# A change to a kernel

A Trainium2 kernel in raw Bass. Each change is traced through the code before it is run; then its result is given, and at the end why.

## The inputs

From the reference program:

~~~python
kernel_name = 'mk_vit_tower_cls_d1_tok_img256_r4_dd69ae'
~~~

The reference program's inputs, by name, type and shape:

~~~text
x: float32 [16, 3, 64, 64]
cls_tok: float32 [1, 1, 64]
L0_tok_ln1_g: float32 [192]
L0_tok_ln1_b: float32 [192]
L0_tok_W1: float32 [192, 64]
L0_tok_b1: float32 [64]
L0_tok_ln2_g: float32 [64]
L0_tok_ln2_b: float32 [64]
L0_tok_Wp1: float32 [64, 64]
L0_tok_bp1: float32 [64]
L0_tok_lnp_g: float32 [64]
L0_tok_lnp_b: float32 [64]
L0_tok_Wp2: float32 [64, 64]
L0_tok_bp2: float32 [64]
L0_attn_Wq: float32 [64, 64]
L0_attn_Wk: float32 [64, 64]
L0_attn_Wv: float32 [64, 64]
L0_attn_bias_table: float32 [1023, 8]
L0_attn_ln_gamma: float32 [64]
L0_attn_ln_beta: float32 [64]
L0_ffn_attention_mask: float32 [8, 1, 1, 1024]
L0_ffn_wr: float32 [64, 1]
L0_ffn_br: float32 [1]
L0_ffn_w1: float32 [64, 256]
L0_ffn_b1: float32 [256]
L0_ffn_w2: float32 [256, 64]
L0_ffn_b2: float32 [64]
~~~

## The kernel

This version passes the check below. Parts that the changes do not touch are left out, as marked.

~~~python
from contextlib import ExitStack
import numpy as np
import concourse.bass as bass
from concourse import mybir
F32 = mybir.dt.float32
I32 = mybir.dt.int32
ALU = mybir.AluOpType
ACT = mybir.ActivationFunctionType
AX = mybir.AxisListType.X
B, J, E, H, D = 16, 64, 64, 8, 8
NP = B // 2
S = 3 * J + 1
PF = 192
PK = PF // 2
NT = 8
HID = 256
U = S + 2 * J
KEEP = int(0.5 * S) - 1
ROUNDS = (KEEP + 7) // 8
G = 4
GC = 2 * S
BT = (5, 3, 4, 2)
CB = (6, 7, 5, 3)
RB = (0, 1, 4, 2)
UB = ((1, 4), (2, 3))
WB = 0
FB = (6, 7, 5, 0)
# ... lines 28 to 34 stand in the diff
LN_EXP = "natural_log_exp_and_others"
EPS = 1e-5
CONST = [("cent", 128), ("same_head", 128), ("headmask", 8), ("half", 2), ("twice_ident", 64)]
TOKW = [("wp1", 64), ("wp2", 64), ("b1", 1), ("bp1", 1), ("bp2", 1), ("cls", 1), ("g2", 1), ("b2", 1),
        ("g3", 1), ("b3", 1), ("a_gamma", 1), ("a_beta", 1), ("ffn_b2", 1)]
ATTW = [("wp2_bd", 128), ("wq_bd", 128), ("wk_bd", 128), ("wv_bd", 128), ("wv", 64), ("wv_pair", 128)]
FFNW = [("ffn_w1", 256), ("ffn_w2", 128), ("ffn_b1", 2), ("wr_rows", NP * 32)]
def columns(fields):
    at, out = 0, {}
# ... lines 44 to 52 left out
def build(nc, patches_tm, patches_fm, w1_pack, identity, const, tokw, attw, ffnw, toeplitz, table_cls,
          br, out):
    with ExitStack() as ctx:
        def sb(name, *shape):
            return ctx.enter_context(nc.sbuf_tensor(name, list(shape), F32))
        def sem(name):
            return ctx.enter_context(nc.semaphore(name))
        bank = [ctx.enter_context(nc.psum_tensor(f"bank{i}", [128, 512], F32)) for i in range(8)]
# ... lines 61 to 65 left out
        tkw = sb("tkw", 128, columns(TOKW)[1])
        atw = sb("atw", 128, columns(ATTW)[1])
        ffw = sb("ffw", 128, columns(FFNW)[1])
        toep = sb("toep", 128, 4, U)
        tcls = sb("tcls", 128, 2, H)
        br_col = sb("br_col", 128, 1)
        def view(tile, fields, name):
            a, b = columns(fields)[0][name]
            return tile[:, a:b]
        ident, cent, half = idn[:, :], view(cst, CONST, "cent"), view(cst, CONST, "half")
# ... lines 76 to 78 left out
        one = sb("one", 128, 1)
        same = sb("same", 128, 128)
        same_image = same[:, :]
# ... lines 82 to 85 left out
        raw = sb("raw", 128, 2)
        ccol = sb("ccol", 128, 4)
        neg_g3 = sb("neg_g3", 128, 1)
        neg_b3 = sb("neg_b3", 128, 1)
        cap = sb("cap", 128, 1)
# ... lines 91 to 93 left out
        wp2s = sb("wp2s", 128, 1)
        wp2c_bd = sb("wp2c_bd", 128, 128)
# ... lines 96 to 102 left out
        us = sb("us", 128, 512)
        ys = sb("ys", 128, 512)
        sq = sb("sq", 128, 512)
        rt = sb("rt", 128, 512)
# ... lines 107 to 111 left out
        h1T = sb("h1T", 128, 512)
# ... lines 113 to 115 left out
        xTm = sb("xTm", 128, NP, J)
        csq = sb("csq", 128, 1)
        rsc = sb("rsc", 128, 1)
        xclsT = sb("xclsT", 128, 1)
        qcls = sb("qcls", 128, 1)
        kcls = sb("kcls", 128, 1)
        vcls = sb("vcls", 128, E)
        qcls_m = sb("qcls_m", 128, 128)
        kcls_m = sb("kcls_m", 128, H)
        kT = sb("kT", 128, NP * J)
        q_bd = sb("q_bd", 128, NP, 128)
        k_h = sb("k_h", 128, H, NP * J)
        vT = sb("vT", 128, NP, J)
        vx = sb("vx", 128, NP, 4, 4, 9)
# ... lines 130 to 141 left out
        cq_cc = sb("cq_cc", 128, 1)
# ... lines 143 to 145 left out
        cq_e = sb("cq_e", 128, NP, J)
# ... lines 147 to 149 left out
        cq_den = sb("cq_den", 128, NP)
        cq_r = sb("cq_r", 128, NP)
# ... lines 152 to 158 stand in the diff
        cterm = sb("cterm", 128, 2, H, D)
        tb = sb("tb", 128, 2, B, E)
        zz = sb("zz", 128, G, 2, S)
        zq = sb("zq", 128, G, GC)
        rstd = sb("rstd", 128, G, GC)
        zr = sb("zr", 128, G, 2, S)
# ... lines 165 to 178 left out
        tie = sb("tie", 128, S)
        chosen = sb("chosen", 128, S)
        mw = sb("mw", 128, S)
        yb = zz[:, :, :, :].rearrange("p g a q -> p g (a q)")
        yw = zr[:, :, :, :].rearrange("p g a q -> p g (a q)")
        res = zq
# ... lines 185 to 197 stand in the diff
            cq_s_ready cq_v_ready cq_den_ready cq_n_ready cq_r_ready cq_o_ready s_psum mx0_ready
            mx_ready den_ready rden_ready o_ready bT_psum zz_ready zc_psum hc_psum zq_ready hq_ready
# ... lines 200 to 205 left out
        @block.sync
        def _(sp):
# ... lines 208 to 213 stand in the diff
            sp.dma_start(ffw[:, :], ffnw).then_inc(s["in_ffnw"], 16)
            sp.dma_start(br_col[:, :], br.unsqueeze(0).broadcast_to([128, 1])).then_inc(s["in_br"], 16)
            for i, g in enumerate((0, 2, 1, 3)):
                sp.wait_ge(s["res01_ready" if g < 2 else "res23_ready"], i // 2 + 1)
                sp.dma_start(out[:, g, :], res[:, g, :]).then_inc(s["out_done"], 16)
            sp.wait_ge(s["out_done"], 16 * G)
        @block.gpsimd
        def _(pool):
            pool.memset(eps[:, :], EPS).then_inc(s["set_pool"], 1)
            pool.memset(inv_pf[:, :], 1.0 / PF).then_inc(s["set_pool"], 1)
            pool.memset(one[:, :], 1.0).then_inc(s["set_pool"], 1)
            pool.memset(same[:, :], 0.0).then_inc(s["set_pool"], 1)
            pool.memset(wg_bd[:, :], 0.0).then_inc(s["set_pool"], 1)
            pool.memset(wp2c_bd[:, :], 0.0).then_inc(s["set_pool"], 1)
            pool.wait_ge(s["set_pool"], 6)
            for i in range(2):
                r = slice(64 * i, 64 * i + 64)
# ... lines 231 to 253 stand in the diff
                pool.tensor_scalar(xTm[:, 4 * a:4 * a + 4, :], xT[:, 4 * a:4 * a + 4, :], xclsT[:, 0:1], None,
                                   ALU.subtract).then_inc(s["xTm_ready"], 1)
            pool.wait_ge(s["kT_ready"], 2)
            for h in range(4):
                pool.tensor_scalar(k_h[:, h, 256:512], kT[:, 256:512], view(cst, CONST, "headmask")[:, h:h + 1],
                                   None, ALU.mult).then_inc(s["kh1_ready"], 1)
            pool.wait_ge(s["cfac_ready"], 2)
            pool.wait_ge(s["cls_qkv"], 3)
# ... lines 262 to 285 left out
        def _(act):
# ... lines 287 to 289 left out
            act.dma_start(pfm[:, 1], patches_fm[:, 1]).then_inc(s["in_fm1"], 16)
# ... lines 291 to 293 left out
            cols = (slice(0, 256), slice(256, 512))
            def inverse_std(dst, mid, src, scale, done):
                act.activation(mid, src, ACT.Ln, bias=eps[:, :], scale=scale).then_inc(s["ln_done"], 1)
                lns[0] += 1
# ... lines 298 to 306 stand in the diff
                            "rs1_ready")
            def square2(a):
                act.wait_ge(s["ys_ready"], a + 1)
                act.wait_ge(s["c0_ready"], 1)
                act.activation(sq[:, cols[a]], ys[:, cols[a]], ACT.Square, bias=ccol[:, 0:1])\
                    .then_inc(s["sq2_ready"], 1)
            def square3(a):
                act.wait_ge(s["z_psum"], a + 1)
                act.wait_ge(s["c1_ready"], 1)
                act.activation(sq[:, cols[a]], bank[2 + a][:, 0:256], ACT.Square, bias=ccol[:, 1:2])\
# ... lines 317 to 323 stand in the diff
                inverse_std(rt[:, cols[a]], rt[:, cols[a]], bank[2 + a][:, 0:256], 1.0 / E, "rs2_ready")
            def std3(a):
                act.wait_ge(s["var3_psum"], a + 1)
# ... lines 327 to 362 stand in the diff
                    .then_inc(s["kT_ready"], 1)
                act.wait_ge(s["q_psum"], a + 1)
                act.activation(q_bd[0:64, 4 * a:4 * a + 4, 0:64],
                               bank[QB[a]][0:64, 0:256].rearrange("p (a j) -> p a j", a=4),
                               ACT.Copy, scale=E ** -0.5).then_inc(s["q_ready"], 1)
            def head_keys(a, heads):
                act.wait_ge(s["kT_ready"], a + 1)
                for h in heads:
                    act.activation(k_h[:, h, 256 * a:256 * a + 256], kT[:, 256 * a:256 * a + 256], ACT.Copy,
                                   scale=view(cst, CONST, "headmask")[:, h:h + 1])\
                        .then_inc(s["kh0_ready" if a == 0 else "kh1_ready"], 1)
            def class_scores_out(a):
                act.wait_ge(s["scls_psum"], a + 1)
# ... lines 376 to 381 stand in the diff
                    act.wait_ge(s["eT_psum"], p - 1)
                act.activation(e[:, p % 2, :], e_in[:, p % 2].rearrange("p h k -> p (h k)"), ACT.Exp)\
                    .then_inc(s["e_ready"], 1)
            def table_out(t, g):
                n = 2 * t + g
                rows_t = 128 if t == 0 else J + 1
                act.wait_ge(s["tb_psum"], n + 1)
                act.activation(tb[0:rows_t, t, 8 * g:8 * g + 8, :],
                               bank[5][0:rows_t, :].rearrange("p (a f) -> p a f", a=8), ACT.Copy)\
                    .then_inc(s["tb0_ready"], 1)
# ... lines 392 to 401 left out
            def softmax_part_out(g):
                act.wait_ge(s["pvT_psum"], g + 1)
                act.activation(pvT[:, 2 * g:2 * g + 2, :],
# ... lines 405 to 430 stand in the diff
                if p - 1 in TABLE_AT:
                    table_out(*TABLE[TABLE_AT.index(p - 1)])
                if p == 2:
                    act.wait_ge(s["vt_psum"], 1)
                    act.activation(vT[:, :, :], bank[5][:, :].rearrange("p (a j) -> p a j", a=NP), ACT.Copy)\
# ... lines 436 to 478 left out
            for m in range(PAIRS):
# ... lines 480 to 482 left out
                for t in range(2):
                    act.activation(gl[:, 2 * (m % SLOTS) + t, :], bank[UB[m % 2][t]][:, 0:GC], ACT.Gelu_apprx_tanh,
                                   bias=b1[:, m % 2:m % 2 + 1]).then_inc(s["gl_ready"], 1)
                if m >= 3 and m % 2:
                    ffn_out((m - 3) // 2)
# ... lines 488 to 493 stand in the diff
                    .then_inc(s["gw_ready"], 1)
            dve.wait_ge(s["colmean_ready"], 1)
            dve.tensor_tensor(gwc[:, :, :], gw[:, :, :], bc(bank[0][0:PK, 0:E], 1, 2), ALU.subtract)\
                .then_inc(s["gwc_ready"], 1)
            dve.wait_ge(s["gwc_ready"], 1)
            dve.tensor_reduce(gws[:, :], gwc[:, :, :], AX, ALU.add).then_inc(s["gwc_ready"], 1)
# ... lines 500 to 502 left out
            cols = (slice(0, 256), slice(256, 512))
            b3 = view(tkw, TOKW, "b3")
# ... lines 505 to 508 left out
            dve.tensor_tensor(raw[:, 0:1], bank[1][:, 0:1], view(tkw, TOKW, "b1"), ALU.add)\
                .then_inc(s["raw0_ready"], 1)
            dve.wait_ge(s["wg_ready"], 1)
            dve.wait_ge(s["set_pool"], 5)
            for i in range(2):
                r = slice(64 * i, 64 * i + 64)
                dve.scalar_tensor_tensor(wg_bd[r, r], wgs[r, :].broadcast_to([64, E]), -1.0 / E, wg[r, :],
                                         ALU.mult, ALU.add).then_inc(s["wg_bd_ready"], 1)
            a0 = columns(TOKW)[0]["bp2"][0]
# ... lines 518 to 527 stand in the diff
                dve.tensor_tensor(st_s[:, t], st[:, t, 2], st[:, t, 5], ALU.add).then_inc(s["st_d_ready"], 1)
                dve.wait_ge(s["st_d_ready"], 3 * a + 1)
                dve.tensor_tensor(st_q[:, t], st_d[:, t], st_d[:, t], ALU.mult).then_inc(s["st_d_ready"], 1)
# ... lines 531 to 536 stand in the diff
                dve.tensor_tensor(ys[:, cols[a]], us[:, cols[a]], bank[4 + a][:, 0:256], ALU.mult)\
                    .then_inc(s["ys_ready"], 1)
            def normal2(a):
                dve.wait_ge(s["rs2_ready"], a + 1)
                dve.scalar_tensor_tensor(y2[:, cols[a]], ys[:, cols[a]], ccol[:, 0:1], rt[:, cols[a]],
                                         ALU.add, ALU.mult).then_inc(s["y2_ready"], 1)
            def normal3(a):
                dve.wait_ge(s["rs3_ready"], a + 1)
                dve.scalar_tensor_tensor(zn[:, cols[a]], bank[2 + a][:, 0:256], ccol[:, 1:2], rt[:, cols[a]],
                                         ALU.add, ALU.mult).then_inc(s["zn_ready"], 1)
                dve.wait_ge(s["zn_ready"], a + 1)
                dve.tensor_scalar(zk[:, cols[a]], zn[:, cols[a]], neg_g3[:, :], cap[:, :], ALU.mult, ALU.min)\
                    .then_inc(s["zk_ready"], 1)
                dve.tensor_scalar(zp[:, cols[a]], zn[:, cols[a]], view(tkw, TOKW, "g3"), b3, ALU.mult, ALU.add)\
                    .then_inc(s["zp_ready"], 1)
            def silu(a):
                dve.wait_ge(s["zp_ready"], a + 1)
                dve.wait_ge(s["sig_ready"], a + 1)
                dve.tensor_tensor(h1T[:, cols[a]], zp[:, cols[a]], sg[:, cols[a]], ALU.mult)\
                    .then_inc(s["h1_ready"], 1)
# ... lines 557 to 590 stand in the diff
                r = slice(64 * i, 64 * i + 64)
# ... lines 592 to 616 stand in the diff
                                  bank[QB[a]][64:128, 0:256].rearrange("p (a j) -> p a j", a=4),
                                  E ** -0.5, None, ALU.mult).then_inc(s["q2_ready"], 1)
            def head_keys(a, heads):
                dve.wait_ge(s["kT_ready"], a + 1)
                for h in heads:
                    dve.tensor_scalar(k_h[:, h, 256 * a:256 * a + 256], kT[:, 256 * a:256 * a + 256],
                                      view(cst, CONST, "headmask")[:, h:h + 1], None, ALU.mult)\
                        .then_inc(s["kh0_ready" if a == 0 else "kh1_ready"], 1)
# ... lines 625 to 650 left out
            def softmax_in(p):
                sc = bank[3 + p % 2][:, :].rearrange("p (h k) -> p h k", h=H)
                dve.wait_ge(s["s_psum"], p + 1)
                dve.tensor_reduce(mx0[:, p, :], sc, AX, ALU.max).then_inc(s["mx0_ready"], 1)
                dve.wait_ge(s["mx0_ready"], p + 1)
                dve.tensor_tensor(mx[:, p, :], mx0[:, p, :], s_cls[:, p, :], ALU.max).then_inc(s["mx_ready"], 1)
                dve.wait_ge(s["mx_ready"], p + 1)
                if p >= 2:
                    dve.wait_ge(s["e_ready"], p - 1)
                dve.tensor_tensor(e_in[:, p % 2], sc, bc(mx[:, p, :], 2, J), ALU.subtract)\
                    .then_inc(s["ein_ready"], 1)
# ... lines 662 to 665 left out
            def normalise(g):
# ... lines 667 to 671 left out
                dve.scalar_tensor_tensor(heads(den), heads(ec), 1.0 / 3.0, pv[:, :, 0, :, D], ALU.mult, ALU.add)\
                    .then_inc(s["den_ready"], 1)
# ... lines 674 to 705 stand in the diff
                if p == 4:
                    dve.wait_ge(s["scls_ready"], 2)
                softmax_in(p)
# ... lines 709 to 719 left out
            def add_parts(g):
                dve.wait_ge(s["pvT_ready"], g + 1)
                dve.wait_ge(s["bT_psum"], g + 1)
                src = bank[BT[g]][:, 0:GC].rearrange("p (a q) -> p a q", a=2)
# ... lines 724 to 804 left out
        def _(pe):
            pe.wait_ge(s["set_pool"], 1)
            def keep_busy(free, columns):
                for at in range(0, columns, 128):
                    pe.matmul(bank[free][:, 0:128], eps[:, :].broadcast_to([128, 128]),
                              eps[:, :].broadcast_to([128, 128]), start=True, stop=True)
            def patch_mean():
                pe.wait_ge(s["set_pool"], 2)
                pe.wait_ge(s["gw_ready"], 2)
                for c in range(2):
                    last = pe.matmul(bank[0][0:PK, 0:E], inv_pf[:, :], gw[:, c, :], start=(c == 0), stop=(c == 1))
                last.then_inc(s["colmean_ready"], 1)
            def first_shift_raw():
                for t in range(2):
                    for c in range(2):
                        last = pe.matmul(bank[1][64 * t:64 * t + 64, 0:1], w1[:, c, :],
# ... lines 821 to 829 left out
            def first_shift_mean():
                pe.wait_ge(s["raw0_ready"], 1)
                pe.matmul(bank[1][:, 4:5], same_image, raw[:, 0:1], start=True, stop=True).then_inc(s["c0_psum"], 1)
            def second_shift_raw():
                pe.wait_ge(s["c23_ready"], 1)
                for t in range(2):
                    r = slice(64 * t, 64 * t + 64)
                    last = pe.matmul(bank[0][r, 1:2], view(tkw, TOKW, "wp1")[r, :], view(tkw, TOKW, "b2")[r, :],
                                     start=True, stop=True)
                last.then_inc(s["raw1_psum"], 1)
            def second_shift_mean():
                pe.wait_ge(s["raw1_ready"], 1)
                pe.wait_ge(s["c0_ready"], 1)
                pe.matmul(bank[1][:, 5:6], same_image, raw[:, 1:2], start=True, stop=True).then_inc(s["c1_psum"], 1)
            def class_variance():
                pe.wait_ge(s["csq_ready"], 1)
                pe.wait_ge(s["raw1_ready"], 1)
                pe.matmul(bank[0][:, 8:9], same_image, csq[:, :], start=True, stop=True).then_inc(s["csv_psum"], 1)
            def class_projections():
                pe.wait_ge(s["xclsT_ready"], 1)
                pe.wait_ge(s["c1_ready"], 1)
                pe.wait_ge(s["in_attw"], 16)
                for i, w in enumerate(("wq_bd", "wk_bd")):
                    pe.matmul(bank[1][:, 16 + i:17 + i], view(atw, ATTW, w), xclsT[:, :], start=True, stop=True)
# ... lines 854 to 868 stand in the diff
                for c in range(2):
                    for t in range(2):
                        last = pe.matmul(bank[2 + a][64 * t:64 * t + 64, 0:256], gwf[:, c, :], pfm[:, a, c, t, :],
                                         start=(c == 0), stop=(c == 1))
                last.then_inc(s["u_psum"], 1)
            def spread1(a):
                pe.wait_ge(s["rs1_ready"], a + 1)
                for i in range(2):
                    for t in range(2):
                        k = 4 * a + 2 * i + t
                        last = pe.matmul(bank[4 + a][64 * t:64 * t + 64, 128 * i:128 * i + 128],
                                         rs1[:, k:k + 1].broadcast_to([128, 64]), ident, start=True, stop=True)
                last.then_inc(s["r1_psum"], 1)
            def variance2(a):
                pe.wait_ge(s["us_ready"], a + 1)
                pe.wait_ge(s["sq2_ready"], a + 1)
                pe.matmul(bank[2 + a][:, 0:256], same_image, sq[:, 256 * a:256 * a + 256], start=True, stop=True)\
                    .then_inc(s["var2_psum"], 1)
# ... lines 887 to 891 left out
            def variance3(a):
                pe.wait_ge(s["ys_ready"], a + 1)
                pe.wait_ge(s["sq3_ready"], a + 1)
                pe.matmul(bank[4 + a][:, 0:256], same_image, sq[:, 256 * a:256 * a + 256], start=True, stop=True)\
                    .then_inc(s["var3_psum"], 1)
# ... lines 897 to 957 stand in the diff
                pe.wait_ge(s["q2_ready"], a + 1)
                if a:
                    pe.wait_ge(s["scls_ready"], 1)
                for p in range(4 * a, 4 * a + 4):
# ... lines 962 to 976 stand in the diff
                          start=True, stop=True).then_inc(s["vt_psum"], 1)
                pe.wait_ge(s["kT_ready"], 2)
                pe.wait_ge(s["scls_ready"], 2)
                pe.matmul(bank[2][:, :], qcls_m[:, :], kT[:, :], start=True, stop=True)\
                    .then_inc(s["cq_psum"], 1)
            def scores(p):
                if p >= 2:
                    pe.wait_ge(s["ein_ready"], p - 1)
                pe.matmul(bank[3 + p % 2][:, :], q_bd[:, p, :], k_h[:, :, 64 * p:64 * p + 64],
# ... lines 986 to 991 stand in the diff
                    last = pe.transpose(bank[6 + p % 2][:, 128 * b:128 * b + 128],
                                        e[:, p % 2, 128 * b:128 * b + 128], ident)
                last.then_inc(s["eT_psum"], 1)
            def weigh(p):
                pe.wait_ge(s["eT_ready"], p + 1)
                k = PVB[p // 2]
                for b in range(4):
                    c = 144 * (p % 2) + 36 * b
                    last = pe.matmul(bank[k][:, c:c + 36], eT[:, p % 2, b, :],
                                     vx[:, p, b].rearrange("p a c -> p (a c)"), start=True, stop=True)
                last.then_inc(s["pv_psum"], 1)
            def table(t, g):
# ... lines 1004 to 1008 left out
                for b in range(4):
                    last = pe.matmul(out_v[:, :, :, b, :].rearrange("q a t c -> q (a t) c"),
# ... lines 1011 to 1013 left out
            def table_turn(g):
                if g == 0:
                    pe.wait_ge(s["tb_ready"], 4)
                for a in range(2):
# ... lines 1018 to 1020 left out
                    last = pe.transpose(bank[BT[g]][:, S * a + 128:S * a + S],
# ... lines 1022 to 1024 left out
            def softmax_turn(g):
# ... lines 1026 to 1029 left out
                    pe.wait_ge(s["pvT_ready"], g)
                for p in (2 * g, 2 * g + 1):
# ... lines 1032 to 1047 stand in the diff
                    pe.wait_ge(s["kh1_ready"], 8)
                if p + 2 < NP:
# ... lines 1050 to 1056 stand in the diff
                if p in TABLE_AT:
                    table(*TABLE[TABLE_AT.index(p)])
# ... lines 1059 to 1076 left out
            def centre(name, g):
                if name == "z":
                    pe.wait_ge(s["zz_ready"], 3 * g + 3)
                    src = zz[:, g].rearrange("p a q -> p (a q)")
                else:
                    pe.wait_ge(s["h2_ready"], 3 * g + 3)
                    src = h2[:, g].rearrange("p a q -> p (a q)")
# ... lines 1084 to 1205 left out
    at = np.arange(U)[None, :] + (J - 1) - np.arange(J)[:, None]
    toep = table[at].reshape(J, U, 4, 2).transpose(3, 0, 2, 1).reshape(128, 4, U)
# ... lines 1208 to 1227 left out
~~~

## The check

Each version is built for the chip and then run in the instruction-level simulator with its race detector on. The run must end, and the outputs must be finite and agree with the reference within bounds. A version can fail by a data race, a semaphore race, a deadlock, NaN or inf, wrong values, a read of memory that it has not written, or a refusal by the build. The simulator fills memory that was never written with NaN and refuses most reads of bytes that still belong to an earlier tile.

## Change 1, to the kernel above

~~~diff
--- before.py
+++ after.py
@@ -28,7 +28,8 @@
 MB = (1, 4, 2, 3)
 PAIRS = 2 * G
 SLOTS = 3
-KB, QB = (4, 6), (2, 5)
+KB, QB = (6, 7), (2, 5)
+VR = (2, 7)
 PVB = (0, 1, 2, 0)
 TABLE = [(0, 0), (0, 1), (1, 0), (1, 1)]
 TABLE_AT = (0, 2, 3, 4)
@@ -152,7 +153,6 @@
         cq_v = sb("cq_v", 128, NP, J)
         cq_n = sb("cq_n", 128, NP)
         cq_o = sb("cq_o", 128, NP)
-        fold1 = sb("fold1", 128, 4, S)
         rT = sb("rT", 128, 4, S)
         cfac0 = sb("cfac0", 128, 2, H)
         cfac = sb("cfac", 128, 2, H)
@@ -185,13 +185,13 @@
         names = """
             in_w1 in_tokw in_tm0 in_tm1 in_fm0 in_fm1 in_ident in_const in_attw in_toep in_ffnw in_br
             set_pool gw_ready colmean_ready gwc_ready gwf_ready wg_ready wg_bd_ready wp2s_ready
-            wp2c_ready raw0_psum raw0_ready c0_psum c0_ready c23_psum c23_ready raw1_psum raw1_ready
+            wp2c_ready raw0_psum raw0_ready c0_psum c0_ready c23_psum c23_ready set_dve raw1_psum raw1_ready
             c1_psum c1_ready neg_ready cap_ready csq_ready csv_psum rsc_ready xclsT_ready cls_psum
             cls_qkv qm_ready hbias_ready hbc_ready st_ready st_d_ready st_v_ready ln_done rs1_ready
             u_psum us_ready r1_psum ys_ready sq2_ready var2_psum rs2_ready y2_ready z_psum sq3_ready
             var3_psum rs3_ready zn_ready zk_ready zp_ready e1_ready l1_ready sig_ready h1_ready h_psum
             sq4_ready var4_psum rs4_ready xT_ready hf_psum hb_ready
-            fold1_ready rT_ready xTm_ready kT_ready kh0_ready kh1_ready rsum_psum cfac_ready
+            fold_psum rT_ready xTm_ready kT_ready kh0_ready kh1_ready rsum_psum cfac_ready
             cq_cc_ready cterm_ready tb0_ready tb_ready k_psum q_psum q_ready q2_ready scls_psum
             scls_ready ein_ready eT_psum e_ready tb_psum pv_psum eT_ready ecin_ready ec_ready pvT_psum
             pvT_ready v_psum vx_ready vx2_ready vt_psum vT_ready cq_psum cq_mx cq_in_ready cq_e_ready
@@ -208,6 +208,8 @@
             sp.dma_start(w1p[:, :], w1_pack).then_inc(s["in_w1"], 16)
             sp.dma_start(ptm[:, 0:4, :], patches_tm[:, 0:4, :]).then_inc(s["in_tm0"], 16)
             sp.dma_start(ptm[:, 4:8, :], patches_tm[:, 4:8, :]).then_inc(s["in_tm1"], 16)
+            sp.wait_ge(s["in_tm1"], 16)
+            sp.wait_ge(s["in_fm1"], 16)
             sp.dma_start(atw[:, :], attw).then_inc(s["in_attw"], 16)
             sp.dma_start(toep[:, :, :], toeplitz).then_inc(s["in_toep"], 16)
             sp.dma_start(tcls[:, :, :], table_cls).then_inc(s["in_toep"], 16)
@@ -231,23 +233,14 @@
                 pool.memset(same[r, r], 1.0).then_inc(s["set_pool"], 1)
             pool.wait_ge(s["set_pool"], 8)
             pool.memset(zeros[:, :], 0.0).then_inc(s["set_pool"], 1)
-            pool.memset(q_bd[:, :, :], 0.0).then_inc(s["set_pool"], 1)
-            pool.memset(vx[:, :, :, :, :], 0.0).then_inc(s["set_pool"], 1)
             pool.memset(o[:, :, :, :, :, :].rearrange("p a t b h d -> p (a t b h d)"), 0.0)\
                 .then_inc(s["set_pool"], 1)
-            pool.wait_ge(s["set_pool"], 12)
+            pool.wait_ge(s["set_pool"], 10)
+            pool.wait_ge(s["set_dve"], 1)
             for h in range(2):
                 pool.memset(vx[64 * h:64 * h + 64, :, :, h::2, 8:9].rearrange("p a b c d -> p (a b) (c d)"),
                             1.0).then_inc(s["set_pool"], 1)
-            pool.wait_ge(s["set_pool"], 14)
-            pool.wait_ge(s["in_toep"], 32)
-            pool.tensor_tensor(fold1[:, :, :], toep[:, :, 0:S], toep[:, :, J:J + S], ALU.add)\
-                .then_inc(s["fold1_ready"], 1)
-            pool.wait_ge(s["fold1_ready"], 1)
-            pool.tensor_tensor(rT[:, :, 0:S - 1], fold1[:, :, 1:S], toep[:, :, 2 * J + 1:2 * J + S], ALU.add)\
-                .then_inc(s["rT_ready"], 1)
-            pool.tensor_tensor(rT[:, :, S - 1:S], fold1[:, :, 0:1], toep[:, :, 2 * J:2 * J + 1], ALU.add)\
-                .then_inc(s["rT_ready"], 1)
+            pool.wait_ge(s["set_pool"], 12)
             pool.wait_ge(s["xclsT_ready"], 1)
             for a in range(2):
                 pool.wait_ge(s["xT_ready"], a + 1)
@@ -298,9 +291,6 @@
                 act.wait_ge(s["ln_done"], lns[0])
                 return act.activation(dst, mid, ACT.Exp, scale=-0.5).then_inc(s[done], 1)
             act.wait_ge(s["set_pool"], 1)
-            def first_out(a):
-                act.wait_ge(s["u_psum"], a + 1)
-                act.activation(us[:, cols[a]], bank[2 + a][:, 0:256], ACT.Copy).then_inc(s["us_ready"], 1)
             def patch_std(a):
                 act.wait_ge(s["st_v_ready"], a + 1)
                 inverse_std(rs1[:, 4 * a:4 * a + 4], lnv[:, 4 * a:4 * a + 4], st_v[:, 4 * a:4 * a + 4], 1.0 / PF,
@@ -317,7 +307,7 @@
                     .then_inc(s["sq3_ready"], 1)
             def square4(a):
                 act.wait_ge(s["h_psum"], a + 1)
-                act.activation(sq[:, cols[a]], bank[6 + a][:, 0:256], ACT.Square, bias=ccol[:, 2:3])\
+                act.activation(sq[:, cols[a]], bank[4 + a][:, 0:256], ACT.Square, bias=ccol[:, 2:3])\
                     .then_inc(s["sq4_ready"], 1)
             def std2(a):
                 act.wait_ge(s["var2_psum"], a + 1)
@@ -327,36 +317,41 @@
                 inverse_std(rt[:, cols[a]], rt[:, cols[a]], bank[4 + a][:, 0:256], 1.0 / E, "rs3_ready")
             def std4(a):
                 act.wait_ge(s["var4_psum"], a + 1)
-                inverse_std(rt[:, cols[a]], rt[:, cols[a]], bank[2 + a][:, 0:256], 1.0 / E, "rs4_ready")
-            def sigmoid(a):
+                inverse_std(rt[:, cols[a]], rt[:, cols[a]], bank[VR[a]][:, 0:256], 1.0 / E, "rs4_ready")
+            def sigmoid_exp(a):
                 act.wait_ge(s["zk_ready"], a + 1)
                 act.wait_ge(s["neg_ready"], 2)
                 act.activation(sg[:, cols[a]], zk[:, cols[a]], ACT.Exp, bias=neg_b3[:, :]).then_inc(s["e1_ready"], 1)
+            def sigmoid_rest(a):
                 act.wait_ge(s["e1_ready"], a + 1)
                 act.activation(sg[:, cols[a]], sg[:, cols[a]], ACT.Ln, bias=one[:, :]).then_inc(s["l1_ready"], 1)
                 act.wait_ge(s["l1_ready"], a + 1)
                 act.activation(sg[:, cols[a]], sg[:, cols[a]], ACT.Exp, scale=-1.0).then_inc(s["sig_ready"], 1)
+            def sigmoid(a):
+                sigmoid_exp(a)
+                sigmoid_rest(a)
             act.wait_ge(s["c23_ready"], 1)
             act.activation(csq[:, :], ccol[:, 3:4], ACT.Square).then_inc(s["csq_ready"], 1)
-            first_out(0)
-            patch_std(0)
-            square2(0)
-            first_out(1)
-            std2(0)
-            patch_std(1)
-            square3(0)
-            square2(1)
-            std3(0)
             act.wait_ge(s["csv_psum"], 1)
             inverse_std(rsc[:, :], rsc[:, :], bank[0][:, 8:9], 1.0 / E, "rsc_ready")
+            patch_std(0)
+            act.wait_ge(s["u_psum"], 1)
+            act.activation(us[:, cols[0]], bank[2][:, 0:256], ACT.Copy).then_inc(s["us_ready"], 1)
+            square2(0)
+            patch_std(1)
+            std2(0)
+            square2(1)
+            square3(0)
             std2(1)
+            std3(0)
+            square3(1)
             sigmoid(0)
-            square3(1)
+            std3(1)
             square4(0)
-            std3(1)
+            sigmoid_exp(1)
             std4(0)
-            sigmoid(1)
-            act.wait_ge(s["set_pool"], 10)
+            sigmoid_rest(1)
+            act.wait_ge(s["set_dve"], 2)
             def keys_queries(a):
                 act.wait_ge(s["k_psum"], a + 1)
                 act.activation(kT[:, 256 * a:256 * a + 256], bank[KB[a]][:, 0:256], ACT.Copy)\
@@ -376,6 +371,11 @@
                 act.activation(s_cls[:, 4 * a:4 * a + 4, :],
                                bank[2][:, 32 * a:32 * a + 32].rearrange("p (a h) -> p a h", a=4), ACT.Copy)\
                     .then_inc(s["scls_ready"], 1)
+            def values_out(a):
+                act.wait_ge(s["v_psum"], a + 1)
+                act.activation(vx[0:64, 4 * a:4 * a + 4, :, 0::2, 0:D].rearrange("p a b t d -> p (a b) t d"),
+                               bank[a][0:64, 0:256].rearrange("p (a t d) -> p a t d", t=2, d=D), ACT.Copy)\
+                    .then_inc(s["vx_ready"], 1)
             def exps(p):
                 act.wait_ge(s["ein_ready"], p + 1)
                 if p >= 2:
@@ -405,26 +405,23 @@
                                bank[1][:, 128 * g:128 * g + 128].rearrange("p (a j) -> p a j", a=2), ACT.Copy)\
                     .then_inc(s["pvT_ready"], 1)
             keys_queries(0)
+            head_keys(0, (6, 7))
             square4(1)
             std4(1)
-            head_keys(0, (6, 7))
-            keys_queries(1)
             class_scores_out(0)
             exps(0)
-            act.wait_ge(s["v_psum"], 1)
-            act.wait_ge(s["set_pool"], 11)
-            act.activation(vx[0:64, :, :, 0::2, 0:D].rearrange("p a b t d -> p (a b) t d"),
-                           bank[0][0:64, :].rearrange("p (a t d) -> p a t d", t=2, d=D), ACT.Copy)\
-                .then_inc(s["vx_ready"], 1)
+            values_out(0)
+            keys_queries(1)
             head_keys(1, (6, 7))
             exps(1)
             weights_out(0)
             class_scores_out(1)
+            values_out(1)
+            table_out(*TABLE[0])
             act.wait_ge(s["hf_psum"], 1)
             act.wait_ge(s["hbias_ready"], 1)
             act.activation(hb[:, :, 0:J], bank[1][:, :].rearrange("p (a j) -> p a j", a=NP), ACT.Identity,
                            bias=hbias[:, :]).then_inc(s["hb_ready"], 1)
-            table_out(*TABLE[0])
             for p in range(2, NP):
                 exps(p)
                 weights_out(p - 1)
@@ -488,6 +485,8 @@
             ffn_out(G - 1)
         @block.vector
         def _(dve):
+            dve.memset(vx[:, :, :, :, :], 0.0).then_inc(s["set_dve"], 1)
+            dve.memset(q_bd[:, :, :], 0.0).then_inc(s["set_dve"], 1)
             dve.wait_ge(s["in_w1"], 16)
             for c in range(2):
                 dve.tensor_scalar(gw[:, c, :], w1[:, c, :], w1p[:, 2 * E + c:2 * E + c + 1], None, ALU.mult)\
@@ -518,10 +517,11 @@
             dve.wait_ge(s["c23_psum"], 1)
             dve.scalar_tensor_tensor(ccol[:, 2:4], bank[0][:, 64:66], -1.0 / E, tkw[:, a0:a0 + 2], ALU.mult, ALU.add)\
                 .then_inc(s["c23_ready"], 1)
-            def patch_stats(a):
+            def patch_stats_load(a):
                 dve.wait_ge(s["in_tm0" if a == 0 else "in_tm1"], 16)
                 for t in range(4 * a, 4 * a + 4):
                     dve.bn_stats(st[:, t, :], ptm[:, t, :]).then_inc(s["st_ready"], 1)
+            def patch_stats_end(a):
                 t = slice(4 * a, 4 * a + 4)
                 dve.wait_ge(s["st_ready"], 4 * a + 4)
                 dve.tensor_tensor(st_d[:, t], st[:, t, 1], st[:, t, 4], ALU.subtract).then_inc(s["st_d_ready"], 1)
@@ -531,6 +531,9 @@
                 dve.wait_ge(s["st_d_ready"], 3 * a + 3)
                 dve.scalar_tensor_tensor(st_v[:, t], st_q[:, t], PF / 4.0, st_s[:, t], ALU.mult, ALU.add)\
                     .then_inc(s["st_v_ready"], 1)
+            def patch_stats(a):
+                patch_stats_load(a)
+                patch_stats_end(a)
             def scaled(a):
                 dve.wait_ge(s["us_ready"], a + 1)
                 dve.wait_ge(s["r1_psum"], a + 1)
@@ -557,34 +560,21 @@
             def normal4(a):
                 dve.wait_ge(s["rs4_ready"], a + 1)
                 dve.scalar_tensor_tensor(xT[:, 4 * a:4 * a + 4, :].rearrange("p a j -> p (a j)"),
-                                         bank[6 + a][:, 0:256], ccol[:, 2:3], rt[:, cols[a]],
+                                         bank[4 + a][:, 0:256], ccol[:, 2:3], rt[:, cols[a]],
                                          ALU.add, ALU.mult).then_inc(s["xT_ready"], 1)
-            patch_stats(0)
+            def fold_out(i):
+                dve.wait_ge(s["fold_psum"], i + 1)
+                src = bank[6 + i][:, 0:2 * S].rearrange("p (b q) -> p b q", b=2)
+                dve.tensor_copy(rT[:, 2 * i:2 * i + 2, 0:S - 1], src[:, :, 1:S]).then_inc(s["rT_ready"], 1)
+                dve.tensor_copy(rT[:, 2 * i:2 * i + 2, S - 1:S], src[:, :, 0:1]).then_inc(s["rT_ready"], 1)
+            dve.tensor_reduce(wp2s[:, :], view(tkw, TOKW, "wp2"), AX, ALU.add).then_inc(s["wp2s_ready"], 1)
             dve.wait_ge(s["c0_psum"], 1)
             dve.wait_ge(s["raw0_ready"], 1)
             dve.scalar_tensor_tensor(ccol[:, 0:1], bank[1][:, 4:5], -1.0 / E, raw[:, 0:1], ALU.mult, ALU.add)\
                 .then_inc(s["c0_ready"], 1)
-            scaled(0)
-            patch_stats(1)
             dve.wait_ge(s["raw1_psum"], 1)
             dve.tensor_tensor(raw[:, 1:2], bank[0][:, 1:2], view(tkw, TOKW, "bp1"), ALU.add)\
                 .then_inc(s["raw1_ready"], 1)
-            normal2(0)
-            dve.wait_ge(s["c1_psum"], 1)
-            dve.wait_ge(s["raw1_ready"], 1)
-            dve.scalar_tensor_tensor(ccol[:, 1:2], bank[1][:, 5:6], -1.0 / E, raw[:, 1:2], ALU.mult, ALU.add)\
-                .then_inc(s["c1_ready"], 1)
-            scaled(1)
-            dve.tensor_scalar(neg_g3[:, :], view(tkw, TOKW, "g3"), -1.0, None, ALU.mult).then_inc(s["neg_ready"], 1)
-            dve.tensor_scalar(neg_b3[:, :], b3, -1.0, None, ALU.mult).then_inc(s["neg_ready"], 1)
-            dve.tensor_scalar(cap[:, :], b3, 60.0, None, ALU.add).then_inc(s["cap_ready"], 1)
-            dve.wait_ge(s["neg_ready"], 1)
-            dve.wait_ge(s["cap_ready"], 1)
-            normal3(0)
-            dve.wait_ge(s["rsc_ready"], 1)
-            dve.tensor_tensor(xclsT[:, :], ccol[:, 3:4], rsc[:, :], ALU.mult).then_inc(s["xclsT_ready"], 1)
-            normal2(1)
-            dve.tensor_reduce(wp2s[:, :], view(tkw, TOKW, "wp2"), AX, ALU.add).then_inc(s["wp2s_ready"], 1)
             dve.wait_ge(s["wp2s_ready"], 1)
             dve.wait_ge(s["set_pool"], 6)
             for i in range(2):
@@ -592,25 +582,48 @@
                 dve.scalar_tensor_tensor(wp2c_bd[r, r], wp2s[r, :].broadcast_to([64, E]), -1.0 / E,
                                          view(tkw, TOKW, "wp2")[r, :], ALU.mult, ALU.add)\
                     .then_inc(s["wp2c_ready"], 1)
-            silu(0)
+            dve.wait_ge(s["c1_psum"], 1)
+            dve.wait_ge(s["raw1_ready"], 1)
+            dve.scalar_tensor_tensor(ccol[:, 1:2], bank[1][:, 5:6], -1.0 / E, raw[:, 1:2], ALU.mult, ALU.add)\
+                .then_inc(s["c1_ready"], 1)
+            dve.tensor_scalar(neg_g3[:, :], view(tkw, TOKW, "g3"), -1.0, None, ALU.mult).then_inc(s["neg_ready"], 1)
+            dve.tensor_scalar(neg_b3[:, :], b3, -1.0, None, ALU.mult).then_inc(s["neg_ready"], 1)
+            dve.tensor_scalar(cap[:, :], b3, 60.0, None, ALU.add).then_inc(s["cap_ready"], 1)
             dve.tensor_tensor(hbias[:, :], view(tkw, TOKW, "bp2"), view(tkw, TOKW, "a_beta"), ALU.add)\
                 .then_inc(s["hbias_ready"], 1)
             dve.tensor_scalar(hb[:, :, J], view(tkw, TOKW, "cls").broadcast_to([128, NP]),
                               view(tkw, TOKW, "a_beta"), None, ALU.add).then_inc(s["hbc_ready"], 1)
-            normal3(1)
+            dve.wait_ge(s["rsc_ready"], 1)
+            dve.tensor_tensor(xclsT[:, :], ccol[:, 3:4], rsc[:, :], ALU.mult).then_inc(s["xclsT_ready"], 1)
+            patch_stats(0)
+            patch_stats_load(1)
+            scaled(0)
+            patch_stats_end(1)
+            dve.wait_ge(s["u_psum"], 2)
+            dve.tensor_copy(us[:, cols[1]], bank[3][:, 0:256]).then_inc(s["us_ready"], 1)
+            scaled(1)
+            normal2(0)
+            dve.wait_ge(s["neg_ready"], 1)
+            dve.wait_ge(s["cap_ready"], 1)
             dve.wait_ge(s["cls_psum"], 1)
             dve.tensor_scalar(qcls[:, :], bank[1][:, 16:17], E ** -0.5, None, ALU.mult).then_inc(s["cls_qkv"], 1)
             dve.tensor_copy(kcls[:, :], bank[1][:, 17:18]).then_inc(s["cls_qkv"], 1)
             dve.tensor_copy(vcls[:, :], bank[1][:, 64:128]).then_inc(s["cls_qkv"], 1)
-            normal4(0)
+            normal2(1)
+            normal3(0)
+            fold_out(0)
+            silu(0)
+            normal3(1)
+            fold_out(1)
             dve.wait_ge(s["in_const"], 16)
             dve.wait_ge(s["cls_qkv"], 2)
             dve.tensor_scalar(qcls_m[:, :], view(cst, CONST, "same_head"), qcls[:, :], None, ALU.mult)\
                 .then_inc(s["qm_ready"], 1)
             dve.tensor_scalar(kcls_m[:, :], view(cst, CONST, "headmask"), kcls[:, :], None, ALU.mult)\
                 .then_inc(s["qm_ready"], 1)
+            normal4(0)
             silu(1)
-            dve.wait_ge(s["set_pool"], 10)
+            dve.wait_ge(s["set_dve"], 2)
             def queries(a):
                 dve.wait_ge(s["q_psum"], a + 1)
                 dve.tensor_scalar(q_bd[64:128, 4 * a:4 * a + 4, 64:128],
@@ -674,32 +687,34 @@
                 dve.wait_ge(s["den_ready"], g + 1)
                 dve.reciprocal(rden[:, ps, :], den[:, ps, :]).then_inc(s["rden_ready"], 1)
                 dve.wait_ge(s["rden_ready"], g + 1)
-                dve.wait_ge(s["set_pool"], 12)
+                dve.wait_ge(s["set_pool"], 10)
                 for t in range(2):
                     r = slice(64 * t, 64 * t + 64)
                     for a in range(2):
                         dve.tensor_tensor(o[r, 2 * g + a, t], pv[r, 4 * a:4 * a + 4, t, :, 0:D],
                                           bc(heads(rden, r)[:, 4 * a:4 * a + 4], 3, D), ALU.mult)\
                             .then_inc(s["o_ready"], 1)
+            def values_out(a):
+                dve.wait_ge(s["v_psum"], a + 1)
+                dve.wait_ge(s["set_dve"], 1)
+                dve.tensor_copy(vx[64:128, 4 * a:4 * a + 4, :, 1::2, 0:D].rearrange("p a b t d -> p (a b) t d"),
+                                bank[a][64:128, 0:256].rearrange("p (a t d) -> p a t d", t=2, d=D))\
+                    .then_inc(s["vx2_ready"], 1)
             queries(0)
-            head_keys(0, range(3))
+            head_keys(0, range(6))
             normal4(1)
-            head_keys(0, range(3, 6))
+            dve.wait_ge(s["scls_ready"], 1)
+            softmax_in(0)
             dve.wait_ge(s["rsum_psum"], 1)
             dve.wait_ge(s["in_toep"], 32)
             for t, n in ((0, 128), (1, J + 1)):
-                dve.scalar_tensor_tensor(cfac[0:n, t, :], bank[0][0:n, 32 + 8 * t:40 + 8 * t], 1.0,
+                dve.scalar_tensor_tensor(cfac[0:n, t, :], bank[1][0:n, 32 + 8 * t:40 + 8 * t], 1.0,
                                          tcls[0:n, t, :], ALU.add, ALU.add).then_inc(s["cfac_ready"], 1)
-            dve.tensor_copy(cq_cc[:, :], bank[0][:, 48:49]).then_inc(s["cq_cc_ready"], 1)
+            dve.tensor_copy(cq_cc[:, :], bank[1][:, 48:49]).then_inc(s["cq_cc_ready"], 1)
             queries(1)
-            dve.wait_ge(s["scls_ready"], 1)
-            softmax_in(0)
+            values_out(0)
             softmax_in(1)
-            dve.wait_ge(s["v_psum"], 1)
-            dve.wait_ge(s["set_pool"], 11)
-            dve.tensor_copy(vx[64:128, :, :, 1::2, 0:D].rearrange("p a b t d -> p (a b) t d"),
-                            bank[0][64:128, :].rearrange("p (a t d) -> p a t d", t=2, d=D))\
-                .then_inc(s["vx2_ready"], 1)
+            values_out(1)
             head_keys(1, (4, 5))
             class_key(0)
             for p in range(2, NP):
@@ -854,15 +869,15 @@
                 pe.matmul(bank[1][:, 64:128], xclsT[0:64, :].broadcast_to([64, 128]),
                           view(atw, ATTW, "wv")[0:64, :], start=True, stop=True).then_inc(s["cls_psum"], 1)
             def class_sums():
-                pe.wait_ge(s["rsc_ready"], 1)
-                pe.wait_ge(s["rT_ready"], 2)
+                pe.wait_ge(s["cls_qkv"], 3)
+                pe.wait_ge(s["rT_ready"], 4)
                 pe.wait_ge(s["in_const"], 16)
                 for t, n in ((0, 128), (1, J + 1)):
                     for b in range(4):
-                        pe.matmul(bank[0][0:n, 32 + 8 * t + 2 * b:34 + 8 * t + 2 * b], rT[:, b, 128 * t:128 * t + n],
+                        pe.matmul(bank[1][0:n, 32 + 8 * t + 2 * b:34 + 8 * t + 2 * b], rT[:, b, 128 * t:128 * t + n],
                                   half, start=True, stop=True)
                 pe.wait_ge(s["qm_ready"], 1)
-                pe.matmul(bank[0][:, 48:49], qcls_m[:, :], kcls[:, :], start=True, stop=True)\
+                pe.matmul(bank[1][:, 48:49], qcls_m[:, :], kcls[:, :], start=True, stop=True)\
                     .then_inc(s["rsum_psum"], 1)
             def project1(a):
                 pe.wait_ge(s["in_fm0" if a == 0 else "in_fm1"], 16)
@@ -897,61 +912,71 @@
             def project3(a):
                 pe.wait_ge(s["wp2c_ready"], 2)
                 pe.wait_ge(s["h1_ready"], a + 1)
-                pe.matmul(bank[6 + a][:, 0:256], wp2c_bd[:, :], h1T[:, 256 * a:256 * a + 256], start=True, stop=True)\
+                pe.matmul(bank[4 + a][:, 0:256], wp2c_bd[:, :], h1T[:, 256 * a:256 * a + 256], start=True, stop=True)\
                     .then_inc(s["h_psum"], 1)
             def variance4(a):
-                pe.wait_ge(s["zn_ready"], a + 1)
+                if a == 0:
+                    pe.wait_ge(s["zn_ready"], 1)
+                else:
+                    pe.wait_ge(s["rT_ready"], 4)
                 pe.wait_ge(s["sq4_ready"], a + 1)
-                pe.matmul(bank[2 + a][:, 0:256], same_image, sq[:, 256 * a:256 * a + 256], start=True, stop=True)\
+                pe.matmul(bank[VR[a]][:, 0:256], same_image, sq[:, 256 * a:256 * a + 256], start=True, stop=True)\
                     .then_inc(s["var4_psum"], 1)
             def keys_queries(a):
                 pe.wait_ge(s["xT_ready"], a + 1)
+                if a == 0:
+                    pe.wait_ge(s["rT_ready"], 2)
                 xTa = xT[:, 4 * a:4 * a + 4, :].rearrange("p a j -> p (a j)")
                 pe.matmul(bank[KB[a]][:, 0:256], view(atw, ATTW, "wk_bd"), xTa, start=True, stop=True)\
                     .then_inc(s["k_psum"], 1)
                 pe.matmul(bank[QB[a]][:, 0:256], view(atw, ATTW, "wq_bd"), xTa, start=True, stop=True)\
                     .then_inc(s["q_psum"], 1)
-            keep_busy(7, 768)
+            def fold(b, cs):
+                pe.wait_ge(s["in_toep"], 32)
+                for c in cs:
+                    last = pe.matmul(bank[6 + b // 2][:, S * (b % 2):S * (b % 2) + S], ident,
+                                     toep[:, b, J * c:J * c + S], start=(c == 0), stop=(c == 2))
+                if b % 2 and c == 2:
+                    last.then_inc(s["fold_psum"], 1)
+            keep_busy(7, 512)
             patch_mean()
             first_shift_raw()
             class_means()
-            keep_busy(7, 256)
+            keep_busy(7, 128)
+            first_shift_mean()
+            second_shift_raw()
+            keep_busy(7, 128)
+            second_shift_mean()
+            class_variance()
+            keep_busy(7, 512)
             pe.wait_ge(s["gwf_ready"], 1)
             project1(0)
-            first_shift_mean()
-            second_shift_raw()
-            keep_busy(7, 384)
+            keep_busy(7, 256)
             pe.wait_ge(s["in_ident"], 16)
             spread1(0)
             project1(1)
-            keep_busy(7, 128)
             variance2(0)
-            second_shift_mean()
-            class_variance()
-            keep_busy(7, 384)
             spread1(1)
+            pe.wait_ge(s["rsc_ready"], 1)
+            keep_busy(0, 256)
             project2(0)
-            keep_busy(7, 128)
+            variance2(1)
+            class_projections()
             variance3(0)
-            variance2(1)
-            keep_busy(7, 256)
-            class_projections()
+            keep_busy(0, 128)
+            fold(0, (0, 1))
             project2(1)
-            keep_busy(7, 128)
+            fold(0, (2,))
+            fold(1, (0,))
             variance3(1)
-            keep_busy(7, 128)
+            fold(1, (1, 2))
             project3(0)
-            keep_busy(7, 128)
+            fold(2, (0, 1))
             variance4(0)
-            keep_busy(7, 256)
+            fold(2, (2,))
+            fold(3, (0, 1, 2))
             keys_queries(0)
             project3(1)
-            class_sums()
-            variance4(1)
-            pe.wait_ge(s["cls_qkv"], 3)
-            pe.matmul(bank[1][:, :], view(atw, ATTW, "wp2_bd"), h1T[:, :], start=True, stop=True)\
-                .then_inc(s["hf_psum"], 1)
-            keys_queries(1)
             def class_scores(a):
                 pe.wait_ge(s["qm_ready"], 2)
                 pe.wait_ge(s["q_ready"], a + 1)
@@ -962,15 +987,21 @@
                     last = pe.matmul(bank[2][:, 8 * p:8 * p + 8], q_bd[:, p, :], kcls_m[:, :],
                                      start=True, stop=True)
                 last.then_inc(s["scls_psum"], 1)
-            def values():
-                pe.wait_ge(s["xTm_ready"], 2)
-                pe.wait_ge(s["cfac_ready"], 2)
-                pe.wait_ge(s["cq_cc_ready"], 1)
-                for p in range(NP):
+            def values(a):
+                pe.wait_ge(s["xTm_ready"], a + 1)
+                if a:
+                    pe.wait_ge(s["cfac_ready"], 2)
+                    pe.wait_ge(s["cq_cc_ready"], 1)
+                for p in range(4 * a, 4 * a + 4):
                     for i in range(2):
-                        last = pe.matmul(bank[0][64 * i:64 * i + 64, 64 * p:64 * p + 64], xTm[:, p, :],
+                        last = pe.matmul(bank[a][64 * i:64 * i + 64, 64 * (p % 4):64 * (p % 4) + 64], xTm[:, p, :],
                                          view(atw, ATTW, "wv_pair")[:, 64 * i:64 * i + 64], start=True, stop=True)
                 last.then_inc(s["v_psum"], 1)
+            def residual_rows():
+                pe.wait_ge(s["vx_ready"], 2)
+                pe.wait_ge(s["vx2_ready"], 2)
+                pe.matmul(bank[1][:, :], view(atw, ATTW, "wp2_bd"), h1T[:, :], start=True, stop=True)\
+                    .then_inc(s["hf_psum"], 1)
             def class_query():
                 pe.wait_ge(s["tb0_ready"], 1)
                 pe.matmul(bank[5][:, :], view(atw, ATTW, "wv_bd"), xTm[:, :, :].rearrange("p a j -> p (a j)"),
@@ -986,6 +1017,8 @@
                           start=True, stop=True).then_inc(s["s_psum"], 1)
             def turn(p):
                 pe.wait_ge(s["e_ready"], p + 1)
+                if p < 2:
+                    pe.wait_ge(s["kT_ready"], p + 1)
                 if p >= 2:
                     pe.wait_ge(s["eT_ready"], p - 1)
                 for b in range(4):
@@ -1032,16 +1065,14 @@
                     last = pe.matmul(bank[1][:, 64 * p:64 * p + 64], o[:, p].rearrange("p t b h d -> p (t b h d)"),
                                      view(cst, CONST, "twice_ident"), start=True, stop=True)
                 last.then_inc(s["pvT_psum"], 1)
-            pe.wait_ge(s["q_ready"], 1)
-            pe.wait_ge(s["q2_ready"], 1)
             class_scores(0)
+            variance4(1)
             pe.wait_ge(s["kh0_ready"], 8)
             scores(0)
             scores(1)
-            values()
-            pe.wait_ge(s["vx_ready"], 1)
-            pe.wait_ge(s["vx2_ready"], 1)
-            pe.wait_ge(s["set_pool"], 14)
+            class_sums()
+            values(0)
+            keys_queries(1)
             for p in range(NP):
                 turn(p)
                 if p + 2 == 4:
@@ -1050,7 +1081,14 @@
                     scores(p + 2)
                 if p == 0:
                     class_scores(1)
+                    values(1)
+                    pe.wait_ge(s["vx_ready"], 1)
+                    pe.wait_ge(s["vx2_ready"], 1)
+                    pe.wait_ge(s["set_pool"], 12)
+                    pe.wait_ge(s["q_ready"], 2)
+                    pe.wait_ge(s["q2_ready"], 2)
                 if p == 1:
+                    residual_rows()
                     class_query()
                 if p == 2:
                     pe.wait_ge(s["vT_ready"], 1)
~~~

### Trace

1. The hunks in order.
- Constants: KB becomes (6, 7); VR = (2, 7) is new.
- `fold1` goes; `fold1_ready` becomes `fold_psum`; `set_dve` is new.
- SP waits for `in_tm1` and `in_fm1` before the later loads.
- Pool drops its q_bd and vx memsets and the toeplitz sums; `set_pool` ends at 12.
- ACT: square4 reads bank 4+a, std4 reads bank VR[a], sigmoid is split, the early order changes, `values_out(a)` is added, and `table_out` moves ahead of hb.
- DVE: two memsets first, stats split, `us` second half, `fold_out`, early order, split values, cfac and cq_cc from bank 1.
- PE: class_sums into bank 1, project3 into bank 4+a, variance4 into VR, `fold`, values(a) into bank a, `residual_rows`, a `kT_ready` wait in turn, and a new order.

2. Counts on `set_pool`. Six memsets, two of `same`, zeros = 9, o = 10, two ones columns = 12. `normalise` waits for 10, PE for 12. The ones go into vx after `pool.wait_ge(s["set_dve"], 1)`, whose increment is the vx memset. DVE is strict FIFO, so 1 means vx and 2 means q_bd. ACT and DVE wait for 2 before q_bd writes. Both zero fills are covered.

3. Does the early phase cycle? PE: first_shift_mean needs raw0; second_shift_raw needs c23; second_shift_mean needs raw1 and c0; class_variance needs csq. DVE makes c0, raw1, wp2c and c1 in that order, then waits for rsc. ACT makes csq, then waits for csv_psum and makes rsc. None of these needs project1 or the patch stats. The lines of class_means are partly left out, so its own waits are unseen; it still precedes first_shift_mean.

4. SP's new waits: `in_tm1` is issued on SP just before, and `in_fm1` on ACT, whose printed issue precedes its compute. `in_attw` and `in_toep` arrive later, and class_projections and `fold` wait for them (16 and 32).

5. us and its semaphore. ACT writes us half 0 (1); DVE writes half 1 after scaled(0) has waited for 1, giving 2. A wait for 1 can therefore be met only by ACT's increment. scaled(1) and variance2(1) wait for 2, and the latter overwrites bank 3 only after the copy has read it. Stats: `st_ready` reaches 4 before end(0) and 8 before end(1); `st_d_ready` runs 1..3, then 4..6. Ordered.

6. Bank 0 as filler: `keep_busy(0, 256)` stands after `pe.wait_ge(s["rsc_ready"], 1)`. Column 8 was read by the Ln before rsc; column 1 is closed by raw1_ready in second_shift_mean, columns 64:66 by c23_ready.

7. Middle chain. DVE: scaled(1), normal2(0), cls_psum, normal2(1), normal3(0), fold_out(0), silu(0), normal3(1), fold_out(1). cls_psum needs variance2(1), which needs square2(1); ACT runs that before square3(0), needing ys_ready 2, already made. fold_out(0) needs variance3(1), thus square3(1), which ACT runs before sigmoid(0). project3(0) needs silu(0); fold_psum 2 needs variance4(0), thus square4(0), after std3(1), whose inputs exist. sigmoid_exp(1) needs normal3(1), before fold_out(1). No cycle.

8. Is the fold arithmetic the same? Slices J*c : J*c+S end at 128+193 = 321 = U. Identity sums give t[q]+t[q+64]+t[q+128]; rT[0:192] takes q = 1..192 and rT[192] takes q = 0, as before. Two outputs need 386 columns of 512. Could start=True of b=1 spoil b=0? The Trainium skill's PSUM page says it clears bits, not data, and b=0 has finished its c=2 by then. fold(2) is interrupted only by variance4(0) in bank 2. fold_psum rises at b=1 and b=3.

9. Banks 6 and 7. fold_out(0) reads 6; keys_queries(0) waits for rT_ready 2. fold_out(1) reads 7; variance4(1) waits for rT_ready 4. keys_queries(1) overwrites 7 after xT_ready 2, which follows std4(1)'s read. turn(0) and turn(1) take 6 and 7 after `kT_ready` 1 and 2. Each handover has its wait.

10. Banks 2 to 5. variance4(0) overwrites z after zn_ready 1. q(0) goes into bank 2 after xT_ready 1, which follows std4(0). project3(a) follows std3(a) through h1. scores(0) in bank 3 comes after rT_ready 4, later on DVE than normal3(1). scores(1) in bank 4 comes after kh0_ready 8 (DVE six, ACT two), which needs xT_ready 1, so normal4(0)'s read is over. q(1) in bank 5 waits for xT_ready 2. ACT and DVE read bank 2 or 5 in halves 0:64 and 64:128, so in different quadrants.

11. Bank 1. class_sums waits for cls_qkv 3, so the class projections are read. values(1) overwrites after cfac_ready 2 and cq_cc_ready 1. residual_rows waits for vx_ready 2 and vx2_ready 2. Could weigh(2), also in bank 1, overrun hb's read? It needs eT_ready 3, from turn(2), from e_ready 3, and ACT issues exps(2) after the hb activation. ACT is strict FIFO, so that closes.

12. Bank 0: values(0) writes, both halves are read, and PE waits for vx_ready 1 and vx2_ready 1 before weigh(0). Shapes: 4*4*2*8 = 256 columns match `vx[.., 4a:4a+4]` merged at steps 144 and 36. Pairs 4 to 7 are certain after residual_rows at p=1. table(0, 0) at p=0 runs with only half 0 waited for; its operand lines are left out. Its output `tb[.., 8*g:8*g+8]` holds eight images, which are pairs 0..3 for g=0; table(0, 1) is at p=2, after vx_ready 2.

13. Late deadlock? ACT: square4(1), std4(1), class_scores_out(0), exps(0), values_out(0), keys_queries(1). PE: class_scores(0) needs q_ready 1 and q2_ready 1; variance4(1) needs square4(1), which needs only project3(1). scores(0) feeds softmax_in(0), and class_sums feeds cfac. At p=0 PE needs e_ready 1, q_ready 2, xTm_ready 2; all are produced without p=0's output. table_out(0) needs p=0's table; hb needs residual_rows at p=1, which waits on values_out(1) of both engines, placed before. turn(1) needs exps(1), also before. class_query's tb0_ready 1 comes before hb on ACT. kh1_ready: 4 Pool + 2 DVE + 2 ACT = 8.

14. DVE reads of its own early writes: wp2s and raw have explicit waits; ccol columns return through ACT's squares or rsc; neg and cap are waited for. PSUM copies are fp32 on DVE, legal.

15. Weighing: every moved bank has a closing wait and no count falls short. The riskiest new access is table(0, 0) and weigh(0) against half-filled vx and bank 0, closed by the vx_ready/vx2_ready waits at p=0 and residual_rows at p=1. The forecast is a pass, with a small remainder for left-out lines.

Verdict before the run: it passes the check (chance of passing: 86 in 100).

### Result

The version passed the check. It also gave the right result on a Trainium2 chip.

## Why change 1 passed

A near version failed with a data race:

~~~text
RaceCondition: Serialization hazard (Pool instruction with Q7 core 0 writing SBUF partitions 64-79 then Pool instruction with Q7 core 4 writing SBUF partitions 64-79): the earlier instruction is Pool instruction #16 and engine Pool is only synchronized with Pool instructions through #14 when the current instruction issues; two Q7 cores both reading, or both writing, the same 16 SBUF partitions at the same time can corrupt data and hang the Pool engine (seen on trn2 hardware). Make the Pool engine wait for the earlier instruction's completion before it issues the current one.
Earlier instruction:
[cut]
~~~

From that version to this one:

~~~diff
--- before.py
+++ after.py
@@ -241,4 +241,5 @@
                 pool.memset(vx[64 * h:64 * h + 64, :, :, h::2, 8:9].rearrange("p a b c d -> p (a b) (c d)"),
                             1.0).then_inc(s["set_pool"], 1)
+            pool.wait_ge(s["set_pool"], 12)
             pool.wait_ge(s["xclsT_ready"], 1)
             for a in range(2):
@@ -1017,4 +1018,6 @@
             def turn(p):
                 pe.wait_ge(s["e_ready"], p + 1)
+                if p < 2:
+                    pe.wait_ge(s["kT_ready"], p + 1)
                 if p >= 2:
                     pe.wait_ge(s["eT_ready"], p - 1)
@@ -1071,5 +1074,4 @@
             values(0)
             keys_queries(1)
-            pe.wait_ge(s["kT_ready"], 1)
             for p in range(NP):
                 turn(p)
~~~

The easiest place to break is inside the Pool queue. The ones loop ends with `vx[64 * h:64 * h + 64, ...]` at h = 1, which starts at partition 64, so core 0 serves 64-79. The next Pool compute is the `xTm` `tensor_scalar`, starting at partition 0, so core 4 serves 64-79. The two write different tensors, but the same 16 partitions through two cores.

`pool.wait_ge(s["set_pool"], 12)` keeps them apart. Increments are 6 + 2 + 1 + 1 + 2 = 12, so 12 includes the last ones memset. The near version lacked this line; the other lines that differ only change the `kT_ready` waits on PE and do not order Pool. Its last wait on Pool's own work was 10; `xclsT_ready` comes from DVE, which by then has waited for `set_pool` only up to 6, so it says nothing about the ones memsets. The message fits: synchronised through #14, earlier instruction #16, core 0 then core 4 on 64-79. The later instruction is cut, so `xTm` as the second of the pair is likely, not shown.

The deciding rule is the message's. The GPSIMD page supports it only in part: consecutive Pool instructions are no barrier between cores.

In the kernel before the change, `pool.wait_ge(s["set_pool"], 14)` stood after the same loop and protected it, ahead of the removed `fold1` sums. The change rewrote that wait to 12. The chip gave the right result for this version; the near version on a chip was not run.

The trace in hindsight. The forecast was right. Its bank and semaphore tracing supports it, mainly steps 7 to 13, but no step examined the Pool self-wait. Step 2 counted `set_pool` to 12 and named `normalise` and PE as waiters, without asking what orders the h = 1 memset before `xTm`; step 15 ranked vx and bank 0 instead. Steps 3 and 12 rested partly on left-out lines (the waits of class_means, the operands of `table`); the pass settles these for the simulator's checks.

To carry over. When Pool work is removed or its waits renumbered, check that a wait on Pool or an explicit drain covers the completion of a Pool instruction starting at partition 64 before a Pool instruction starting at partition 0 touches the same partitions in the same way (both reading, or both writing), even in another tensor.
